# A change to a kernel

A Trainium2 kernel in raw Bass. Each change is traced through the code before it is run; then its result is given, and at the end why.

## The inputs

From the reference program:

~~~python
kernel_name = 'mk_conv_seq_d4_conv_nhwc768_r4_d43897'
~~~

The reference program's inputs, by name, type and shape:

~~~text
x: float32 [4, 16, 16, 192]
L0_conv_norm1_scale: float32 [192]
L0_conv_norm1_bias: float32 [192]
L0_conv_qkv_w: float32 [192, 576]
L0_conv_qkv_b: float32 [576]
L0_conv_rel_pos_h: float32 [27, 16]
L0_conv_rel_pos_w: float32 [27, 16]
L0_conv_proj_w: float32 [192, 192]
L0_conv_proj_b: float32 [192]
L0_conv_norm2_scale: float32 [192]
L0_conv_norm2_bias: float32 [192]
L0_conv_fc1_w: float32 [192, 768]
L0_conv_fc1_b: float32 [768]
L0_conv_fc2_w: float32 [768, 192]
L0_conv_fc2_b: float32 [192]
L1_conv_w1: float32 [8, 24, 24, 2]
L1_conv_b1: float32 [8, 24, 2]
L1_conv_w2: float32 [8, 24, 24, 2]
L1_conv_b2: float32 [8, 24, 2]
L2_conv_ln1_w: float32 [192]
L2_conv_ln1_b: float32 [192]
L2_conv_qkv_w: float32 [192, 576]
L2_conv_qkv_b: float32 [576]
L2_conv_proj_w: float32 [192, 192]
L2_conv_proj_b: float32 [192]
L2_conv_rel_pos_h: float32 [27, 16]
L2_conv_rel_pos_w: float32 [27, 16]
L2_conv_ln2_w: float32 [192]
L2_conv_ln2_b: float32 [192]
L2_conv_fc1_w: float32 [192, 768]
L2_conv_fc1_b: float32 [768]
L2_conv_fc2_w: float32 [768, 192]
L2_conv_fc2_b: float32 [192]
L3_conv_w1: float32 [2, 8, 24, 24]
L3_conv_b1: float32 [2, 8, 24]
L3_conv_w2: float32 [2, 8, 24, 24]
L3_conv_b2: float32 [2, 8, 24]
~~~

## The kernel

This version passes the check below. Parts that the changes do not touch are left out, as marked.

~~~python
from contextlib import ExitStack
import numpy as np
import concourse.bass as bass
from concourse import mybir
F32 = mybir.dt.float32
ALU = mybir.AluOpType
ACT = mybir.ActivationFunctionType
AX = mybir.AxisListType.X
IMAGES, SIDE, CH = 4, 16, 192
WIN = 14
EDGE = SIDE - WIN
PLACES = SIDE * SIDE
TOKENS = IMAGES * PLACES
TILES = TOKENS // 128
HALF = CH // 2
HEADS, HD = 12, 16
QUADS = HEADS // 4
GROUP = HALF // HD
HID = 4 * CH
HID_TILES = HID // 128
CODES = 2 * IMAGES
BIAS_ROW = 4 * HD
CODE_ROW = BIAS_ROW + 2 * WIN
AUG = CODE_ROW + CODES
PAD_RIGHT = WIN * (WIN - EDGE)
PAD_LOW = PAD_RIGHT + EDGE * (WIN - EDGE)
KEYS = TOKENS + PAD_RIGHT + PAD_LOW
HW_ROWS = WIN // 2
HALF_WIN = HW_ROWS * WIN
MAIN = IMAGES * WIN * WIN
RIGHT = IMAGES * WIN * EDGE
LOW = IMAGES * EDGE * SIDE
BIG = 1e30
HALF_COLS = SIDE // 2 + 1
MODES = SIDE * HALF_COLS
MCHUNK = MODES // 2
LAMBDA = 0.01
EPS = (1e-6, 1e-5)
def _places():
    h, w = np.divmod(np.arange(PLACES), SIDE)
    return h, w
# ... lines 42 to 45 left out
        at = b * PLACES + np.arange(PLACES)
# ... lines 47 to 62 left out
def _query_codes():
    out = np.zeros((CODES, TOKENS), np.float32)
    for b in range(IMAGES):
        out[b, MAIN + b * WIN * EDGE:MAIN + (b + 1) * WIN * EDGE] = 1.0
        for r in range(EDGE):
            at = MAIN + RIGHT + (EDGE * b + r) * SIDE
            out[b, at:at + WIN] = 1.0
            out[IMAGES + b, at + WIN:at + SIDE] = 1.0
    return out
# ... lines 72 to 99 left out
PROJ = []
# ... lines 101 to 103 left out
PROJ += [("v", 0, 0, "act"), ("v", 1, 0, "dve"), ("v", 2, 0, "act"), ("v", 3, 0, "dve"), ("v", 4, 0, "dve")]
def taken_out(j):
    who = PROJ[j][3]
    return who, sum(p[3] == who for p in PROJ[:j + 1])
def job(kind, group, part):
    return [p[:3] for p in PROJ].index((kind, group, part))
UNITS = [(b, h) for b in range(IMAGES) for h in range(HEADS)]
UNITS += [(IMAGES + s, 4 * q + n) for q in range(QUADS) for s in range(2) for n in range(4)]
N_UNITS = len(UNITS)
RING = 3
P_RING = 4
T_RING = 6
TURN_LAG = 3
PV_LAG = 4
def o_job(u):
    b, h = UNITS[u]
    return min(b, IMAGES) * QUADS + h // 4
LAST = [max(u // 4 for u in range(N_UNITS) if o_job(u) == j) for j in range((IMAGES + 1) * QUADS)]
def turned_by(u):
    return ("dve", (u + 3) // 3) if u % 3 == 0 else ("act", u - u // 3)
class Named:
    pass
def build(nc, t, out):
    ctx = ExitStack()
    with ctx:
        def sb(name, shape):
            return ctx.enter_context(nc.sbuf_tensor(name, shape, F32))
        def sem(name):
            return ctx.enter_context(nc.semaphore(name))
        m = Named()
        m.bank = [ctx.enter_context(nc.psum_tensor(f"bank{i}", [128, 512], F32)) for i in range(8)]
        m.qaug = sb("qaug", [128, HEADS, TOKENS])
        m.kaug = sb("kaug", [AUG, QUADS, KEYS])
        m.x = sb("x_tok", [128, IMAGES, 2, CH])
        m.xb = sb("x_plus_bias", [128, IMAGES, 2, CH])
        m.yT = sb("yT", [HALF, 2, TOKENS])
        m.norm_q = sb("norm_or_q", [128, 2 * TOKENS])
        m.xn = m.norm_q[:, 0:TILES * CH].rearrange("p (i c) -> p i c", c=CH)
        m.qW = m.norm_q[0:HALF, :].rearrange("p (a n) -> p a n", a=2)
        m.probs = sb("probs", [128, P_RING, 4 * HALF_WIN])
        m.probsT = sb("probsT", [128, T_RING, 4 * HALF_WIN])
        m.v = sb("v_padded", [128, 2 * IMAGES + 2, HEADS, 32])
        m.stats = sb("stats", [128, TILES, 6])
        m.meanvar = sb("meanvar", [128, TILES, 2])
        m.var, m.std, m.rstd = (sb(n, [128, TILES]) for n in ("var_eps", "std", "rstd"))
        m.negmax = sb("negmax", [128, P_RING, 2])
        m.sums = sb("sums", [128, P_RING, 2])
        m.recip = sb("recip", [128, P_RING, 2])
        m.qb4 = sb("qb4", [HALF, 2, 2])
        m.yW = m.probsT[0:HALF].rearrange("p a n -> p (a n)")[:, 0:2 * TOKENS].rearrange("p (a n) -> p a n", a=2)
        arena = sb("arena", [128, 9216])
        def carve(base, at, rows, *dims):
            n = int(np.prod(dims))
            view = base[0:rows, at:at + n]
            names = "abcde"[:len(dims)]
            if len(dims) > 1:
                view = view.rearrange(f"p ({' '.join(names)}) -> p {' '.join(names)}",
                                      **{k: d for k, d in zip(names, dims)})
            return view, at + n
        m.qT, at = carve(arena, 0, HALF, 2, TOKENS)
        m.kT, at = carve(arena, at, HALF, 2, KEYS)
        m.relhT, at = carve(arena, at, GROUP * WIN, 2, TOKENS)
        m.relwT, at = carve(arena, at, GROUP * WIN, 2, TOKENS)
        m.oT, at = carve(arena, 0, 128, QUADS, TOKENS)
        m.hidT, _ = carve(arena, at, 128, HID_TILES, TOKENS)
        m.xf, at = carve(arena, 0, HALF, 2, 2, IMAGES * MODES)
        m.o2, at = carve(arena, at, MCHUNK, 2, 2, IMAGES, CH)
        m.clip1, at = carve(arena, at, MCHUNK, 2, 2 * CH)
        m.o1, at = carve(arena, at, HALF + 1, 2, 2, IMAGES * MODES)
        m.mix, at = carve(arena, 0, 128, 4, 2, CH)
        m.ef, at = carve(arena, at, 128, 2, 2, CH)
        m.hpart, at = carve(arena, at, 128, 2, 2 * CH)
        m.z, at = carve(arena, at, HALF, 2, 2, IMAGES, MODES)
        m.an, at = carve(arena, at, HALF, 2, IMAGES * MODES)
        m.ak, at = carve(arena, at, HALF, 2, IMAGES * MODES)
        qflat = m.qaug[:, :, :].rearrange("p a b -> p (a b)")
        m.o1n, at = carve(qflat, 0, HALF, 2, 2, IMAGES * MODES)
        m.o2k, at = carve(qflat, at, HALF, 2, IMAGES * MODES)
        m.s, at = carve(qflat, at, HALF, 2, IMAGES * MODES)
        m.clip3, at = carve(qflat, at, HALF, 2, IMAGES * MODES)
        m.hs, at = carve(qflat, at, HALF, 2, 4, MODES)
        m.hef, at = carve(qflat, at, HALF, 2, 2, MODES)
        m.gb, at = carve(qflat, at, MCHUNK, 2, 2, IMAGES, CH)
        c = {name: sb(name, list(t[name].shape))
             for name in ("space_fwd", "flip", "inverse", "chan_fwd", "chan_back", "ident")}
        c["space_back"] = c["inverse"]
        w = [{}, {}]
        ATT = ("vecs", "qkv", "rel", "cols", "rows", "proj", "fc1", "fc2")
        for l in range(2):
            for name in ATT:
                shared = l == 1 and name in ("qkv", "proj", "fc1", "fc2")
                w[l][name] = w[0][name] if shared else sb(f"{name}{l}", list(t[f"{name}{l}"].shape))
        f1, f3 = Named(), Named()
        f1.w1 = sb("f1_w1", [HALF, 3, 2, HALF])
        f1.b1 = sb("f1_b1", [HALF, 2, 2])
        f1.w2 = sb("f1_w2", [HALF + 1, 3, 2, HALF])
        f3.w = sb("f3_w", [HALF, 2, 2, 2 * HALF])
        f3.mixw = sb("f3_mixw", [HALF, 2, 2, 2 * HALF])
        f3.b = sb("f3_b", [HALF, 2, 2, 2])
        x_loaded = [sem(f"x_loaded{b}") for b in range(IMAGES)]
# ... lines 204 to 211 left out
        def stage(name, takers="act dve"):
            s = Named()
            s.pe = sem(f"{name}_pe")
            s.act = sem(f"{name}_act") if "act" in takers else None
            s.dve = sem(f"{name}_dve") if "dve" in takers else None
            return s
# ... lines 218 to 234 left out
        A = [attention_sems(0), attention_sems(1)]
# ... lines 236 to 245 left out
        def raster(ap):
            return ap.rearrange("k (b r w) -> k b r w", b=IMAGES, r=SIDE)
        def main(ap):
            return ap[:, 0:MAIN].rearrange("k (b r w) -> k b r w", b=IMAGES, r=WIN)
        def right(ap):
            return ap[:, MAIN:MAIN + RIGHT].rearrange("k (b r w) -> k b r w", b=IMAGES, r=WIN)
        def low(ap):
            return ap[:, MAIN + RIGHT:TOKENS].rearrange("k (b r w) -> k b r w", b=IMAGES, r=EDGE)
        def to_window_order(copy, dst, src, lo, hi):
            top = min(hi, WIN)
            copy(main(dst)[:, :, lo:top], src[:, :, 0:top - lo, 0:WIN])
            last = copy(right(dst)[:, :, lo:top], src[:, :, 0:top - lo, WIN:SIDE])
            return copy(low(dst), src[:, :, top - lo:hi - lo, :]) if hi > WIN else last
        def window(ap, s):
            return raster(ap)[:, :, 0:WIN, WIN:SIDE] if s == 0 else raster(ap)[:, :, WIN:SIDE, :]
        EDGE_TOKENS = (RIGHT, LOW)
        EDGE_AT = (MAIN, MAIN + RIGHT)
        EDGE_PADS = ((TOKENS, PAD_RIGHT), (TOKENS + PAD_RIGHT, PAD_LOW))
        def turned_size(u):
            b = UNITS[u][0]
            return (HALF_WIN, 4 * HALF_WIN) if b < IMAGES else (EDGE_TOKENS[b - IMAGES], EDGE_TOKENS[b - IMAGES])
        def wait_for(eng, st, who, n):
            eng.wait_ge(st.act if who == "act" else st.dve, n)
        KEY_PIECES = (((0, 0, 3), (1, 4, 5)), ((1, 6, 7), (2, 8, 11)))
        AUG_LANDED = [16 * (3 * 4 + sum(p[0] == quad for g in KEY_PIECES for p in g)) for quad in range(QUADS)]
        block = ctx.enter_context(nc.Block())
        @block.sync
        def _(sp):
            x_dram = t["x"].rearrange("b h w c -> b (h w) c").rearrange("b (t p) c -> b p t c", p=128)
            for b in range(IMAGES):
                sp.dma_start(m.x[:, b], x_dram[b]).then_inc(x_loaded[b], 16)
            sp.dma_start(c["ident"][:, :], t["ident"]).then_inc(ident_loaded, 16)
            def load(l, name, s):
                sp.dma_start(w[l][name][:], t[f"{name}{l}"]).then_inc(s, 16)
            for name in ("vecs", "qkv", "rel"):
                load(0, name, A[0].loaded[name])
            sp.dma_start(m.kaug[BIAS_ROW:AUG], t["key_rows"].unsqueeze(1).broadcast_to([AUG - BIAS_ROW, QUADS, KEYS]))\
              .then_inc(aug_rows_loaded, 16)
            sp.dma_start(m.qaug[CODE_ROW:AUG], t["query_codes"].unsqueeze(1).broadcast_to([CODES, HEADS, TOKENS]))\
              .then_inc(aug_rows_loaded, 16)
            sp.wait_ge(q_zeroed, 1)
            for name in ("rows", "cols", "proj", "fc1", "fc2"):
                load(0, name, A[0].loaded["late"])
            sp.dma_start(f1.w1[:, 0:2], t["f1_w1"]).then_inc(spectral_loaded, 16)
            sp.dma_start(f1.w2[:, 0:2], t["f1_w2"]).then_inc(spectral_loaded, 16)
            sp.dma_start(f1.b1[:], t["f1_b1"]).then_inc(spectral_loaded, 16)
            sp.dma_start(f3.w[:], t["f3_w"]).then_inc(spectral_loaded, 16)
            sp.dma_start(f3.b[:], t["f3_b"]).then_inc(spectral_loaded, 16)
            for name in ("space_fwd", "flip", "inverse", "chan_fwd", "chan_back"):
                sp.dma_start(c[name][:], t[name]).then_inc(spectral_loaded, 16)
            load(1, "vecs", A[1].loaded["vecs"])
            load(1, "rel", A[1].loaded["rel"])
            for name in ("rows", "cols"):
                load(1, name, A[1].loaded["late"])
            for l in range(2):
                s = A[l]
                if l == 1:
                    sp.wait_ge(A[0].proj_in.pe, len(PROJ))
                    load(1, "qkv", s.loaded["qkv"])
                    sp.wait_ge(A[0].out_proj.pe, IMAGES)
                    load(1, "proj", s.loaded["late"])
                    sp.wait_ge(A[0].fc1.pe, 2 * HID_TILES)
                    load(1, "fc1", s.loaded["late"])
                    sp.wait_ge(A[0].fc2.pe, IMAGES)
                    load(1, "fc2", s.loaded["late"])
                for g in range(2):
                    for kind in ("q", "k", "rel_h", "rel_w"):
                        if kind == "q":
                            sp.wait_ge(s.q_ordered, g + 1)
                        else:
                            wait_for(sp, s.proj_in, *taken_out(job(kind, g, 1)))
                        if kind == "k":
                            sp.wait_ge(s.kpad_set, g + 1)
                            for quad, first, last in KEY_PIECES[g]:
                                sp.dma_start(m.kaug[HD * (first % 4):HD * (last % 4 + 1), quad, :],
                                             m.kT[HD * (first % GROUP):HD * (last % GROUP + 1), g]).then_inc(s.aug[quad], 16)
                            continue
                        for n in range(GROUP):
                            head = GROUP * g + n
                            if kind == "q":
                                lo = HD * (head % 4)
                                sp.dma_start(m.qaug[lo:lo + HD, head, :], m.qW[HD * n:HD * (n + 1), g]).then_inc(s.aug[head // 4], 16)
                            else:
                                lo, src = (BIAS_ROW, m.relhT) if kind == "rel_h" else (BIAS_ROW + WIN, m.relwT)
                                sp.dma_start(m.qaug[lo:lo + WIN, head, :], src[n:GROUP * WIN:GROUP, g]).then_inc(s.aug[head // 4], 16)
                if l == 1:
                    sp.wait_ge(S1.inv.pe, IMAGES)
                    sp.dma_start(c["space_back"][:], t["space_back"]).then_inc(space_back_loaded, 16)
            out_dram = out.rearrange("b h w c -> b (h w) c").rearrange("b (t p) c -> b p t c", p=128)
            for b in range(IMAGES):
                sp.wait_ge(S3.inv.dve, b + 1)
                sp.dma_start(out_dram[b], m.xb[:, b]).then_inc(stored, 16)
            sp.wait_ge(stored, 16 * IMAGES)
        @block.gpsimd
        def _(pool):
            pool.memset(m.qaug[0:BIAS_ROW], 0.0).then_inc(q_zeroed, 1)
            pool.memset(m.v[:], 0.0).then_inc(v_zeroed, 1)
            def attention(l, x_ready):
                s = A[l]
                pool.wait_ge(s.loaded["vecs"], 16)
                for g in range(2):
                    if l == 1 and g == 0:
                        pool.wait_ge(S1.inv.pe, IMAGES)
                        pool.wait_ge(S1.inv.dve, IMAGES)
                    pool.tensor_copy(m.kT[:, g, TOKENS:KEYS], w[l]["vecs"][:, 6 + g:7 + g].broadcast_to([HALF, KEYS - TOKENS]))\
                        .then_inc(s.kpad_set, 1)
                pool.wait_ge(s.ln[0].act, 2)
                pool.wait_ge(s.ln[0].dve, 2)
                for half in range(2):
                    to_window_order(pool.tensor_copy, m.yW[:, half], raster(m.yT[:, half]), 0, SIDE).then_inc(s.y_ordered, 1)
                for g in range(2):
                    wait_for(pool, s.proj_in, *taken_out(job("q", g, 1)))
                    to_window_order(pool.tensor_copy, m.qW[:, g], raster(m.qT[:, g]), 0, SIDE).then_inc(s.q_ordered, 1)
                pool.wait_ge(s.loaded["late"], 16 * 5)
                for b in range(IMAGES):
                    x_ready(pool, b)
                    pool.tensor_tensor(m.xb[:, b], m.x[:, b], w[l]["rows"][:, 0:1].broadcast_to([128, 2, CH]), ALU.add)\
                        .then_inc(s.bias_added, 1)
                for b in range(IMAGES):
                    pool.wait_ge(s.out_proj.dve, b + 1)
                    pool.tensor_tensor(m.xb[:, b], m.x[:, b], w[l]["rows"][:, 1:2].broadcast_to([128, 2, CH]), ALU.add)\
                        .then_inc(s.bias_added, 1)
            attention(0, lambda eng, b: eng.wait_ge(x_loaded[b], 16))
            pool.wait_ge(spectral_loaded, 16 * 10)
            pool.tensor_scalar(f1.w1[:, 2], f1.w1[:, 1], -1.0, None, ALU.mult).then_inc(weights_mixed, 1)
            pool.tensor_scalar(f1.w2[0:HALF, 2], f1.w2[0:HALF, 1], -1.0, None, ALU.mult).then_inc(weights_mixed, 1)
            pool.tensor_tensor(f3.mixw[:, :, 0], f3.w[:, :, 0], f3.w[:, :, 1], ALU.add).then_inc(weights_mixed, 1)
            pool.tensor_tensor(f3.mixw[:, :, 1], f3.w[:, :, 0], f3.w[:, :, 1], ALU.subtract).then_inc(weights_mixed, 1)
            pool.wait_ge(weights_mixed, 4)
            pool.tensor_scalar(f3.mixw[:], f3.mixw[:], 0.5, None, ALU.mult).then_inc(weights_mixed, 1)
            attention(1, lambda eng, b: eng.wait_ge(S1.inv.dve, b + 1))
        @block.tensor
        def _(pe):
            mm = nc.tensor.matmul
            def turn_norm(s, ln, bank0):
                for g in range(2):
                    for half in range(2):
                        pe.wait_ge(ln.done, 4 * g + 4)
                        for i in range(4):
                            last = nc.tensor.transpose(m.bank[bank0 + 2 * g + half][0:HALF, 128 * i:128 * (i + 1)],
                                                       m.xn[:, 4 * g + i, HALF * half:HALF * (half + 1)], c["ident"][:])
                        last.then_inc(ln.pe, 1)
            def attention(l):
# ... lines 389 to 391 left out
                turn_norm(s, s.ln[0], 0)
                pe.wait_ge(s.loaded["qkv"], 16)
                pe.wait_ge(s.loaded["rel"], 16)
                for j, (kind, g, part, _) in enumerate(PROJ):
                    if j >= 4:
# ... lines 397 to 415 left out
                    else:
                        pe.wait_ge(s.y_ordered, 2)
                        for tile in range(2):
                            n = HALF_WIN if g < IMAGES else EDGE_TOKENS[tile]
                            at = HALF_WIN * (2 * g + tile) if g < IMAGES else EDGE_AT[tile]
                            for half in range(2):
                                last = mm(bank[0:n, CH * tile:CH * (tile + 1)], m.yW[:, half, at:at + n], wl["qkv"][:, half, 2 * CH:3 * CH],
                                          start=half == 0, stop=half == 1)
                    last.then_inc(s.proj_in.pe, 1)
                if l == 0:
                    pe.wait_ge(aug_rows_loaded, 16 * 2)
                for step in range(N_UNITS + PV_LAG):
                    if step < N_UNITS:
                        b, h = UNITS[step]
                        if step >= RING:
                            pe.wait_ge(s.probs, step - RING + 1)
                        if step < HEADS and h % 4 == 0:
                            pe.wait_ge(s.aug[h // 4], AUG_LANDED[h // 4])
                        q, k = m.qaug[0:AUG, h], m.kaug[:, h // 4, 0:TOKENS]
                        bank = m.bank[step % RING]
                        if b < IMAGES:
                            keys = raster(k)[:, b, 0:WIN, 0:WIN]
                            for part in range(2):
                                at = HALF_WIN * (2 * b + part)
                                last = mm(bank[0:HALF_WIN, 2 * HALF_WIN * part:2 * HALF_WIN * (part + 1)], q[:, at:at + HALF_WIN], keys,
                                          start=True, stop=True)
                        else:
                            e = b - IMAGES
                            n, (pad_at, pads) = EDGE_TOKENS[e], EDGE_PADS[e]
                            asking = q[:, EDGE_AT[e]:EDGE_AT[e] + n]
                            mm(bank[0:n, 0:n], asking, window(k, e), start=True, stop=True)
                            last = mm(bank[0:n, n:n + pads], asking, m.kaug[:, h // 4, pad_at:pad_at + pads], start=True, stop=True)
                        last.then_inc(s.scores, 1)
                    if TURN_LAG <= step < N_UNITS + TURN_LAG:
                        u = step - TURN_LAG
                        b, h = UNITS[u]
                        if u == 0:
                            pe.wait_ge(s.proj_in.act, taken_out(job("v", 2, 0))[1])
                            pe.wait_ge(s.proj_in.dve, taken_out(job("v", 4, 0))[1])
                        pe.wait_ge(s.normed, u + 1)
                        if u >= RING:
                            wait_for(pe, s.turn, *turned_by(u - RING))
                        bank = m.bank[RING + u % RING]
                        if b < IMAGES:
                            for key in range(2):
                                for part in range(2):
                                    at = HALF_WIN * (2 * key + part)
                                    src = m.probs[0:HALF_WIN, u % P_RING, HALF_WIN * (2 * part + key):HALF_WIN * (2 * part + key + 1)]
                                    last = nc.tensor.transpose(bank[0:HALF_WIN, at:at + HALF_WIN], src, c["ident"][0:HALF_WIN, 0:HALF_WIN])
                        else:
                            n = EDGE_TOKENS[b - IMAGES]
                            last = nc.tensor.transpose(bank[0:n, 0:n], m.probs[0:n, u % P_RING, 0:n], c["ident"][0:n, 0:n])
                        last.then_inc(s.turn.pe, 1)
                    if step >= PV_LAG and (step - PV_LAG) % 4 == 3:
                        burst = (step - PV_LAG) // 4
                        units = range(4 * burst, 4 * burst + 4)
                        j = o_job(4 * burst)
                        for who in ("act", "dve"):
                            wait_for(pe, s.turn, who, max(turned_by(u)[1] for u in units if turned_by(u)[0] == who))
                        if j >= 2 and o_job(4 * burst - 1) != j:
                            pe.wait_ge(s.oT_out, j - 1)
                        e = UNITS[4 * burst][0] - IMAGES
                        for key in range(2 if e < 0 else 1):
                            for u in units:
                                b, h = UNITS[u]
                                n, keys, at, cols = ((HALF_WIN, 2 * b + key, 0, 2 * HALF_WIN) if e < 0 else
                                                     (EDGE_TOKENS[e], 2 * IMAGES + e, EDGE_AT[e] - MAIN, EDGE_TOKENS[e]))
                                last = mm(m.bank[6 + j % 2][32 * (h % 4):32 * (h % 4) + 32, at:at + cols], m.v[0:n, keys, h],
                                          m.probsT[0:n, u % T_RING, cols * key:cols * (key + 1)], start=key == 0, stop=key == 1 or e >= 0)
                        last.then_inc(s.pv, 1)
                pe.wait_ge(s.oT_out, len(LAST))
                pe.wait_ge(s.loaded["late"], 16 * 5)
                for b in range(IMAGES):
                    for tile in range(2):
                        for quad in range(QUADS):
                            at = PLACES * b + 128 * tile
                            last = mm(m.bank[b][:, CH * tile:CH * (tile + 1)], m.oT[:, quad, at:at + 128], wl["proj"][:, quad],
                                      start=quad == 0, stop=quad == QUADS - 1)
                    last.then_inc(s.out_proj.pe, 1)
                turn_norm(s, s.ln[1], 4)
                for j in range(2 * HID_TILES):
# ... lines 497 to 502 left out
                    else:
                        pe.wait_ge(s.fc1.act, j - 3)
                    for half in range(2):
                        last = mm(m.bank[j % 4][:, :], wl["fc1"][:, half, 128 * hid:128 * (hid + 1)], m.yT[:, half, 512 * g:512 * (g + 1)],
                                  start=half == 0, stop=half == 1)
                    last.then_inc(s.fc1.pe, 1)
                for b in range(IMAGES):
                    pe.wait_ge(s.fc1.act, HID_TILES * (b // 2 + 1))
                    for tile in range(2):
                        at = PLACES * b + 128 * tile
                        for hid in range(HID_TILES):
                            last = mm(m.bank[4 + b][:, CH * tile:CH * (tile + 1)], m.hidT[:, hid, at:at + 128], wl["fc2"][:, hid],
                                      start=hid == 0, stop=hid == HID_TILES - 1)
                    last.then_inc(s.fc2.pe, 1)
            def spectral1():
                pe.wait_ge(spectral_loaded, 16 * 10)
                for j in range(8):
                    b, half = divmod(j, 2)
                    pe.wait_ge(A[0].fc2.dve, b + 1)
                    if j >= 4:
                        wait_for(pe, S1.fwd, ("act", "dve")[j % 2], (j - 4) // 2 + 1)
# ... lines 524 to 560 left out
            def spectral3():
                for b in range(IMAGES):
                    pe.wait_ge(A[1].fc2.dve, b + 1)
                    for half in range(2):
                        for tile in range(2):
# ... lines 566 to 639 left out
        def _(act):
            run = nc.scalar.activation
            def take_norm(wl, ln, bank0, col):
                for g in range(2):
                    act.wait_ge(ln.var, g + 1)
                    run(m.std[:, 4 * g:4 * g + 4], m.var[:, 4 * g:4 * g + 4], ACT.Sqrt).then_inc(ln.std, 1)
                for g in range(2):
                    act.wait_ge(ln.pe, 2 * g + 1)
                    run(m.yT[:, 0, 512 * g:512 * (g + 1)], m.bank[bank0 + 2 * g][0:HALF, :], ACT.Identity,
                        scale=wl["vecs"][:, col:col + 1], bias=wl["vecs"][:, col + 2:col + 3]).then_inc(ln.act, 1)
            def attention(l):
                s, wl = A[l], w[l]
                act.wait_ge(s.loaded["vecs"], 16)
                take_norm(wl, s.ln[0], 0, 0)
                act.wait_ge(s.qb_scaled, 1)
                act.wait_ge(s.loaded["late"], 16 * 5)
                for j, (kind, g, part, who) in enumerate(PROJ):
                    if who != "act":
# ... lines 658 to 663 left out
                    elif kind == "rel_h":
                        ins = to_window_order(lambda dst, src: run(dst, src, ACT.Copy), m.relhT[:, g],
                                              bank[0:GROUP * WIN, :].rearrange("k (r b w) -> k b r w", r=8, b=IMAGES), 8 * part, 8 * part + 8)
                    else:
                        if l == 0 and g == 0:
                            act.wait_ge(v_zeroed, 1)
                        ins = run(m.v[0:HALF_WIN, 2 * g:2 * g + 2, :, 0:HD],
                                  bank[0:HALF_WIN, 0:2 * CH].rearrange("k (t h c) -> k t h c", t=2, c=HD), ACT.Copy)
                    ins.then_inc(s.proj_in.act, 1)
                for step in range(N_UNITS + PV_LAG + 1):
                    if step < N_UNITS:
                        b, h = UNITS[step]
                        act.wait_ge(s.max, step + 1)
                        if step >= P_RING:
                            act.wait_ge(s.turn.pe, step - P_RING + 1)
                        bank, slot = m.bank[step % RING], step % P_RING
                        if b < IMAGES:
                            for part in range(2):
                                cols = slice(2 * HALF_WIN * part, 2 * HALF_WIN * (part + 1))
                                ins = run(m.probs[0:HALF_WIN, slot, cols], bank[0:HALF_WIN, cols], ACT.Exp,
                                          bias=m.negmax[0:HALF_WIN, slot, part:part + 1], accum_out=m.sums[0:HALF_WIN, slot, part:part + 1])
                        else:
                            e = b - IMAGES
                            n, keys = EDGE_TOKENS[e], EDGE_TOKENS[e] + EDGE_PADS[e][1]
                            ins = run(m.probs[0:n, slot, 0:keys], bank[0:n, 0:keys], ACT.Exp, bias=m.negmax[0:n, slot, 0:1],
                                      accum_out=m.sums[0:n, slot, 0:1])
                        ins.then_inc(s.probs, 1)
                    if TURN_LAG <= step < N_UNITS + TURN_LAG and turned_by(step - TURN_LAG)[0] == "act":
                        u = step - TURN_LAG
                        act.wait_ge(s.turn.pe, u + 1)
                        if u >= T_RING:
                            act.wait_ge(s.pv, (u - T_RING) // 4 + 1)
                        n, cols = turned_size(u)
                        run(m.probsT[0:n, u % T_RING, 0:cols], m.bank[RING + u % RING][0:n, 0:cols], ACT.Copy).then_inc(s.turn.act, 1)
                    for j, burst in enumerate(LAST):
                        if step == 4 * burst + 3 + PV_LAG + 1:
                            act.wait_ge(s.pv, burst + 1)
                            bank, o = m.bank[6 + j % 2], m.oT[:, j % QUADS]
                            bias = wl["cols"][:, HID_TILES + j % QUADS:HID_TILES + j % QUADS + 1]
                            if j < IMAGES * QUADS:
                                ins = run(raster(o)[:, j // QUADS, 0:WIN, 0:WIN], bank[:, 0:2 * HALF_WIN].rearrange("k (r w) -> k r w", r=WIN),
                                          ACT.Identity, bias=bias)
                            else:
                                run(window(o, 0), bank[:, 0:RIGHT].rearrange("k (b r w) -> k b r w", b=IMAGES, r=WIN), ACT.Identity, bias=bias)
                                ins = run(window(o, 1), bank[:, RIGHT:RIGHT + LOW].rearrange("k (b r w) -> k b r w", b=IMAGES, r=EDGE),
                                          ACT.Identity, bias=bias)
                            ins.then_inc(s.oT_out, 1)
                take_norm(wl, s.ln[1], 4, 10)
                for j in range(2 * HID_TILES):
                    g, hid = divmod(j, HID_TILES)
                    act.wait_ge(s.fc1.pe, j + 1)
                    run(m.hidT[:, hid, 512 * g:512 * (g + 1)], m.bank[j % 4][:, :], ACT.Gelu, bias=wl["cols"][:, hid:hid + 1])\
                        .then_inc(s.fc1.act, 1)
            def spectral1():
                for j in range(0, 8, 2):
                    b, half = divmod(j, 2)
                    act.wait_ge(S1.fwd.pe, j + 1)
                    run(m.xf[:, half, :, MODES * b:MODES * (b + 1)], m.bank[j % 4][0:HALF, 0:2 * MODES].rearrange("k (a n) -> k a n", a=2),
                        ACT.Copy, scale=1.0 / SIDE).then_inc(S1.fwd.act, 1)
                for j in range(0, 8, 2):
                    g, half = j // 4, j // 2 % 2
                    act.wait_ge(S1.mlp1.pe, j + 1)
                    run(m.o1[0:HALF, half, 0, 2 * MODES * g:2 * MODES * (g + 1)], m.bank[4 + j % 4][0:HALF, 0:2 * MODES], ACT.Relu,
                        bias=f1.b1[:, 0, half:half + 1]).then_inc(S1.mlp1.act, 1)
            def spectral3():
# ... lines 729 to 732 left out
                for j in range(8):
# ... lines 734 to 737 left out
                    if mix == 3:
                        dst = m.hpart[0:HALF, half, 0:2 * MODES]
                        run(dst, m.bank[j % 4][0:HALF, 0:2 * MODES], ACT.Copy).then_inc(S3.fwd.act, 1)
                    else:
                        run(m.z[:, half, :, 2 * mix], m.bank[j % 4][0:HALF, 0:2 * MODES].rearrange("k (a n) -> k a n", a=2), ACT.Copy)\
                            .then_inc(S3.fwd.act, 1)
                for j in (0, 2):
                    act.wait_ge(S3.chan.pe, j + 1)
                    run(m.ak[:, j // 2, 0:2 * MODES], m.bank[4 + j][0:HALF, 0:2 * MODES], ACT.Copy).then_inc(S3.chan.act, 1)
                for j in range(0, 8, 2):
                    half, g = j // 4, j // 2 % 2
# ... lines 749 to 756 left out
                for j in range(8):
# ... lines 758 to 762 left out
                    if mix == 3:
                        run(m.hpart[0:MCHUNK, chunk, :], bank, ACT.Copy).then_inc(S3.back.act, 1)
                    else:
                        run(m.gb[:, :, chunk, 2 * mix], bank.rearrange("k (a n) -> k a n", a=2), ACT.Copy).then_inc(S3.back.act, 1)
            attention(0)
            spectral1()
# ... lines 769 to 771 left out
        def _(dve):
            def normalise(ln, x_ready, eps):
                for g in range(2):
# ... lines 775 to 781 left out
                    dve.wait_ge(ln.mean, 4 * g + 4)
                    dve.tensor_scalar(m.var[:, 4 * g:4 * g + 4], m.meanvar[:, 4 * g:4 * g + 4, 1], eps, None, ALU.add).then_inc(ln.var, 1)
                    dve.wait_ge(ln.std, g + 1)
                    dve.reciprocal(m.rstd[:, 4 * g:4 * g + 4], m.std[:, 4 * g:4 * g + 4]).then_inc(ln.rstd, 1)
                    dve.wait_ge(ln.rstd, g + 1)
                    for i in range(4 * g, 4 * g + 4):
                        dve.tensor_scalar(m.xn[:, i], m.x[:, i // 2, i % 2], m.meanvar[:, i, 0:1], m.rstd[:, i:i + 1],
                                          ALU.subtract, ALU.mult).then_inc(ln.done, 1)
            def take_norm(wl, ln, bank0, col):
                for g in range(2):
                    dve.wait_ge(ln.pe, 2 * g + 2)
                    dve.tensor_scalar(m.yT[:, 1, 512 * g:512 * (g + 1)], m.bank[bank0 + 2 * g + 1][0:HALF, :],
                                      wl["vecs"][:, col + 1:col + 2], wl["vecs"][:, col + 3:col + 4], ALU.mult, ALU.add).then_inc(ln.dve, 1)
            def attention(l, x_ready):
                s, wl = A[l], w[l]
                normalise(s.ln[0], x_ready, EPS[l])
                dve.wait_ge(s.loaded["vecs"], 16)
                dve.tensor_scalar(m.qb4[:, l], wl["vecs"][:, 4:6], HD ** -0.5, None, ALU.mult).then_inc(s.qb_scaled, 1)
                take_norm(wl, s.ln[0], 0, 0)
                for j, (kind, g, part, who) in enumerate(PROJ):
# ... lines 802 to 815 left out
                    else:
                        for e in range(2):
                            n = EDGE_TOKENS[e]
                            ins = dve.tensor_copy(m.v[0:n, 2 * IMAGES + e, :, 0:HD],
                                                  bank[0:n, CH * e:CH * (e + 1)].rearrange("k (h c) -> k h c", c=HD))
                    ins.then_inc(s.proj_in.dve, 1)
                for step in range(N_UNITS + TURN_LAG):
                    if 1 <= step < N_UNITS + 1:
                        u = step - 1
                        n, parts = turned_size(u)[0], 2 if UNITS[u][0] < IMAGES else 1
                        dve.wait_ge(s.probs, u + 1)
                        dve.reciprocal(m.recip[0:n, u % P_RING, 0:parts], m.sums[0:n, u % P_RING, 0:parts]).then_inc(s.recip, 1)
                    if step < N_UNITS:
                        b, h = UNITS[step]
                        dve.wait_ge(s.scores, step + 1)
                        bank, slot = m.bank[step % RING], step % P_RING
                        if b < IMAGES:
                            ins = dve.tensor_reduce(m.negmax[0:HALF_WIN, slot], bank[0:HALF_WIN, 0:4 * HALF_WIN].rearrange("k (a n) -> k a n", a=2),
                                                    AX, ALU.max, negate=True)
                        else:
                            n, keys = EDGE_TOKENS[b - IMAGES], EDGE_TOKENS[b - IMAGES] + EDGE_PADS[b - IMAGES][1]
                            ins = dve.tensor_reduce(m.negmax[0:n, slot, 0:1], bank[0:n, 0:keys], AX, ALU.max, negate=True)
                        ins.then_inc(s.max, 1)
                    if 1 <= step < N_UNITS + 1:
                        dve.wait_ge(s.recip, u + 1)
                        cols = 2 * HALF_WIN if parts == 2 else turned_size(u)[1]
                        n = turned_size(u)[0]
                        for part in range(parts):
                            p = m.probs[0:n, u % P_RING, cols * part:cols * (part + 1)]
                            ins = dve.tensor_scalar(p, p, m.recip[0:n, u % P_RING, part:part + 1], None, ALU.mult)
                        ins.then_inc(s.normed, 1)
                    if step >= TURN_LAG and turned_by(step - TURN_LAG)[0] == "dve":
                        u = step - TURN_LAG
                        dve.wait_ge(s.turn.pe, u + 1)
                        if u >= T_RING:
                            dve.wait_ge(s.pv, (u - T_RING) // 4 + 1)
                        n, cols = turned_size(u)
                        dve.tensor_copy(m.probsT[0:n, u % T_RING, 0:cols], m.bank[RING + u % RING][0:n, 0:cols]).then_inc(s.turn.dve, 1)
                for b in range(IMAGES):
                    dve.wait_ge(s.out_proj.pe, b + 1)
                    dve.wait_ge(s.bias_added, b + 1)
                    dve.tensor_tensor(m.x[:, b], m.bank[b][:, 0:2 * CH].rearrange("k (t c) -> k t c", t=2), m.xb[:, b], ALU.add)\
                       .then_inc(s.out_proj.dve, 1)
                normalise(s.ln[1], lambda b: dve.wait_ge(s.out_proj.dve, b + 1), EPS[l])
                take_norm(wl, s.ln[1], 4, 10)
                for b in range(IMAGES):
                    dve.wait_ge(s.fc2.pe, b + 1)
                    dve.wait_ge(s.bias_added, IMAGES + b + 1)
                    dve.tensor_tensor(m.x[:, b], m.bank[4 + b][:, 0:2 * CH].rearrange("k (t c) -> k t c", t=2), m.xb[:, b], ALU.add)\
                       .then_inc(s.fc2.dve, 1)
            def spectral1():
                dve.memset(m.o1[HALF:HALF + 1, :, 0], 1.0).then_inc(o1_ones_set, 1)
                for j in range(1, 8, 2):
                    b, half = divmod(j, 2)
                    dve.wait_ge(S1.fwd.pe, j + 1)
                    dve.tensor_scalar(m.xf[:, half, :, MODES * b:MODES * (b + 1)],
                                      m.bank[j % 4][0:HALF, 0:2 * MODES].rearrange("k (a n) -> k a n", a=2),
                                      1.0 / SIDE, None, ALU.mult).then_inc(S1.fwd.dve, 1)
                for j in range(1, 8, 2):
                    g, half = j // 4, j // 2 % 2
# ... lines 876 to 890 left out
            def unmix(dst, g, h, stage_sem):
                dve.tensor_tensor(dst(0, 1), g[0], h[1], ALU.add)
                dve.tensor_tensor(dst(1, 1), g[1], h[0], ALU.subtract)
                dve.tensor_tensor(dst(0, 3), g[0], h[1], ALU.subtract)
                dve.tensor_tensor(dst(1, 3), g[1], h[0], ALU.add).then_inc(stage_sem, 1)
            def spectral3():
                dve.wait_ge(A[1].fc2.dve, IMAGES)
                dve.tensor_tensor(m.mix[:, 2:4], m.x[:, 0:2], m.x[:, 2:4], ALU.subtract).then_inc(S3.mixed, 1)
                dve.tensor_tensor(m.ef[:], m.x[:, 0:2], m.x[:, 2:4], ALU.add).then_inc(S3.ef, 1)
# ... lines 900 to 942 left out
                for b in range(IMAGES):
                    dve.wait_ge(S3.inv.pe, b + 1)
                    dve.scalar_tensor_tensor(m.xb[:, b], m.bank[b][:, 0:2 * CH].rearrange("k (t c) -> k t c", t=2),
                                             1.0 / (TOKENS * CH), m.x[:, b], ALU.mult, ALU.add).then_inc(S3.inv.dve, 1)
            attention(0, lambda b: dve.wait_ge(x_loaded[b], 16))
            spectral1()
            attention(1, lambda b: dve.wait_ge(S1.inv.dve, b + 1))
            spectral3()
def _halves(v):
    return v.reshape(2, HALF).T
def _block_diagonal(blocks):
    n = blocks.shape[-1]
    out = np.zeros((HALF, 2, HALF), blocks.dtype)
    for i in range(8):
        lo = n * (i % 4)
        out[lo:lo + n, i // 4, lo:lo + n] = blocks[i]
    return out
# ... lines 960 to 972 left out
        cols = np.zeros((128, HID_TILES + QUADS), np.float32)
        cols[:, :HID_TILES] = g("fc1_b").reshape(HID_TILES, 128).T
        proj = np.zeros((128, QUADS, CH), np.float32)
# ... lines 976 to 997 left out
def kernel(**inputs):
# ... lines 999 to 1004 left out
    for name, a in laid.items():
        a = np.ascontiguousarray(a)
        arrays[f"in_{name}"] = a
        args[name] = nc.dram_tensor(f"in_{name}", a.shape, mybir.dt.from_np(a.dtype), kind="ExternalInput").ap()
    out = nc.dram_tensor("out", (IMAGES, SIDE, SIDE, CH), F32, kind="ExternalOutput").ap()
# ... lines 1010 to 1013 left out
~~~

## The check

Each version is built for the chip and then run in the instruction-level simulator with its race detector on. The run must end, and the outputs must be finite and agree with the reference within bounds. A version can fail by a data race, a semaphore race, a deadlock, NaN or inf, wrong values, a read of memory that it has not written, or a refusal by the build. The simulator fills memory that was never written with NaN and refuses most reads of bytes that still belong to an earlier tile.

## Change 1, to the kernel above

~~~diff
--- before.py
+++ after.py
@@ -110,11 +110,12 @@
 UNITS = [(b, h) for b in range(IMAGES) for h in range(HEADS)]
 UNITS += [(IMAGES + s, 4 * q + n) for q in range(QUADS) for s in range(2) for n in range(4)]
 N_UNITS = len(UNITS)
-RING = 3
+S_RING = 4
+TURN_RING = 3
 P_RING = 4
-T_RING = 6
+T_RING = 7
 TURN_LAG = 3
-PV_LAG = 4
+PV_LAG = 6
 def o_job(u):
     b, h = UNITS[u]
     return min(b, IMAGES) * QUADS + h // 4
@@ -132,6 +133,7 @@
             return ctx.enter_context(nc.semaphore(name))
         m = Named()
         m.bank = [ctx.enter_context(nc.psum_tensor(f"bank{i}", [128, 512], F32)) for i in range(8)]
+        m.o = m.bank[7][:, :].rearrange("p (a n) -> p a n", a=2)
         m.qaug = sb("qaug", [128, HEADS, TOKENS])
         m.kaug = sb("kaug", [AUG, QUADS, KEYS])
         m.x = sb("x_tok", [128, IMAGES, 2, CH])
@@ -191,7 +193,7 @@
         ATT = ("vecs", "qkv", "rel", "cols", "rows", "proj", "fc1", "fc2")
         for l in range(2):
             for name in ATT:
-                shared = l == 1 and name in ("qkv", "proj", "fc1", "fc2")
+                shared = l == 1 and name in ("qkv", "rows", "proj", "fc1", "fc2")
                 w[l][name] = w[0][name] if shared else sb(f"{name}{l}", list(t[f"{name}{l}"].shape))
         f1, f3 = Named(), Named()
         f1.w1 = sb("f1_w1", [HALF, 3, 2, HALF])
@@ -295,8 +297,7 @@
                 sp.dma_start(c[name][:], t[name]).then_inc(spectral_loaded, 16)
             load(1, "vecs", A[1].loaded["vecs"])
             load(1, "rel", A[1].loaded["rel"])
-            for name in ("rows", "cols"):
-                load(1, name, A[1].loaded["late"])
+            load(1, "cols", A[1].loaded["late"])
             for l in range(2):
                 s = A[l]
                 if l == 1:
@@ -304,6 +305,8 @@
                     load(1, "qkv", s.loaded["qkv"])
                     sp.wait_ge(A[0].out_proj.pe, IMAGES)
                     load(1, "proj", s.loaded["late"])
+                    sp.wait_ge(A[0].bias_added, 2 * IMAGES)
+                    load(1, "rows", s.loaded["late"])
                     sp.wait_ge(A[0].fc1.pe, 2 * HID_TILES)
                     load(1, "fc1", s.loaded["late"])
                     sp.wait_ge(A[0].fc2.pe, IMAGES)
@@ -356,6 +359,15 @@
                 for g in range(2):
                     wait_for(pool, s.proj_in, *taken_out(job("q", g, 1)))
                     to_window_order(pool.tensor_copy, m.qW[:, g], raster(m.qT[:, g]), 0, SIDE).then_inc(s.q_ordered, 1)
+                for u in range(N_UNITS):
+                    n, cols = turned_size(u)
+                    pool.wait_ge(s.recip, u + 1)
+                    p, by = m.probs[0:n, u % P_RING, 0:cols], m.recip[0:n, u % P_RING]
+                    if UNITS[u][0] < IMAGES:
+                        p = p.rearrange("k (a n) -> k a n", a=2)
+                        pool.tensor_tensor(p, p, by.unsqueeze(2).broadcast_to([n, 2, cols // 2]), ALU.mult).then_inc(s.normed, 1)
+                    else:
+                        pool.tensor_scalar(p, p, by[:, 0:1], None, ALU.mult).then_inc(s.normed, 1)
                 pool.wait_ge(s.loaded["late"], 16 * 5)
                 for b in range(IMAGES):
                     x_ready(pool, b)
@@ -427,12 +439,12 @@
                 for step in range(N_UNITS + PV_LAG):
                     if step < N_UNITS:
                         b, h = UNITS[step]
-                        if step >= RING:
-                            pe.wait_ge(s.probs, step - RING + 1)
+                        if step >= S_RING:
+                            pe.wait_ge(s.probs, step - S_RING + 1)
                         if step < HEADS and h % 4 == 0:
                             pe.wait_ge(s.aug[h // 4], AUG_LANDED[h // 4])
                         q, k = m.qaug[0:AUG, h], m.kaug[:, h // 4, 0:TOKENS]
-                        bank = m.bank[step % RING]
+                        bank = m.bank[step % S_RING]
                         if b < IMAGES:
                             keys = raster(k)[:, b, 0:WIN, 0:WIN]
                             for part in range(2):
@@ -453,9 +465,9 @@
                             pe.wait_ge(s.proj_in.act, taken_out(job("v", 2, 0))[1])
                             pe.wait_ge(s.proj_in.dve, taken_out(job("v", 4, 0))[1])
                         pe.wait_ge(s.normed, u + 1)
-                        if u >= RING:
-                            wait_for(pe, s.turn, *turned_by(u - RING))
-                        bank = m.bank[RING + u % RING]
+                        if u >= TURN_RING:
+                            wait_for(pe, s.turn, *turned_by(u - TURN_RING))
+                        bank = m.bank[S_RING + u % TURN_RING]
                         if b < IMAGES:
                             for key in range(2):
                                 for part in range(2):
@@ -480,7 +492,7 @@
                                 b, h = UNITS[u]
                                 n, keys, at, cols = ((HALF_WIN, 2 * b + key, 0, 2 * HALF_WIN) if e < 0 else
                                                      (EDGE_TOKENS[e], 2 * IMAGES + e, EDGE_AT[e] - MAIN, EDGE_TOKENS[e]))
-                                last = mm(m.bank[6 + j % 2][32 * (h % 4):32 * (h % 4) + 32, at:at + cols], m.v[0:n, keys, h],
+                                last = mm(m.o[32 * (h % 4):32 * (h % 4) + 32, j % 2, at:at + cols], m.v[0:n, keys, h],
                                           m.probsT[0:n, u % T_RING, cols * key:cols * (key + 1)], start=key == 0, stop=key == 1 or e >= 0)
                         last.then_inc(s.pv, 1)
                 pe.wait_ge(s.oT_out, len(LAST))
@@ -676,7 +688,7 @@
                         act.wait_ge(s.max, step + 1)
                         if step >= P_RING:
                             act.wait_ge(s.turn.pe, step - P_RING + 1)
-                        bank, slot = m.bank[step % RING], step % P_RING
+                        bank, slot = m.bank[step % S_RING], step % P_RING
                         if b < IMAGES:
                             for part in range(2):
                                 cols = slice(2 * HALF_WIN * part, 2 * HALF_WIN * (part + 1))
@@ -694,11 +706,11 @@
                         if u >= T_RING:
                             act.wait_ge(s.pv, (u - T_RING) // 4 + 1)
                         n, cols = turned_size(u)
-                        run(m.probsT[0:n, u % T_RING, 0:cols], m.bank[RING + u % RING][0:n, 0:cols], ACT.Copy).then_inc(s.turn.act, 1)
+                        run(m.probsT[0:n, u % T_RING, 0:cols], m.bank[S_RING + u % TURN_RING][0:n, 0:cols], ACT.Copy).then_inc(s.turn.act, 1)
                     for j, burst in enumerate(LAST):
                         if step == 4 * burst + 3 + PV_LAG + 1:
                             act.wait_ge(s.pv, burst + 1)
-                            bank, o = m.bank[6 + j % 2], m.oT[:, j % QUADS]
+                            bank, o = m.o[:, j % 2], m.oT[:, j % QUADS]
                             bias = wl["cols"][:, HID_TILES + j % QUADS:HID_TILES + j % QUADS + 1]
                             if j < IMAGES * QUADS:
                                 ins = run(raster(o)[:, j // QUADS, 0:WIN, 0:WIN], bank[:, 0:2 * HALF_WIN].rearrange("k (r w) -> k r w", r=WIN),
@@ -828,7 +840,7 @@
                     if step < N_UNITS:
                         b, h = UNITS[step]
                         dve.wait_ge(s.scores, step + 1)
-                        bank, slot = m.bank[step % RING], step % P_RING
+                        bank, slot = m.bank[step % S_RING], step % P_RING
                         if b < IMAGES:
                             ins = dve.tensor_reduce(m.negmax[0:HALF_WIN, slot], bank[0:HALF_WIN, 0:4 * HALF_WIN].rearrange("k (a n) -> k a n", a=2),
                                                     AX, ALU.max, negate=True)
@@ -836,21 +848,13 @@
                             n, keys = EDGE_TOKENS[b - IMAGES], EDGE_TOKENS[b - IMAGES] + EDGE_PADS[b - IMAGES][1]
                             ins = dve.tensor_reduce(m.negmax[0:n, slot, 0:1], bank[0:n, 0:keys], AX, ALU.max, negate=True)
                         ins.then_inc(s.max, 1)
-                    if 1 <= step < N_UNITS + 1:
-                        dve.wait_ge(s.recip, u + 1)
-                        cols = 2 * HALF_WIN if parts == 2 else turned_size(u)[1]
-                        n = turned_size(u)[0]
-                        for part in range(parts):
-                            p = m.probs[0:n, u % P_RING, cols * part:cols * (part + 1)]
-                            ins = dve.tensor_scalar(p, p, m.recip[0:n, u % P_RING, part:part + 1], None, ALU.mult)
-                        ins.then_inc(s.normed, 1)
                     if step >= TURN_LAG and turned_by(step - TURN_LAG)[0] == "dve":
                         u = step - TURN_LAG
                         dve.wait_ge(s.turn.pe, u + 1)
                         if u >= T_RING:
                             dve.wait_ge(s.pv, (u - T_RING) // 4 + 1)
                         n, cols = turned_size(u)
-                        dve.tensor_copy(m.probsT[0:n, u % T_RING, 0:cols], m.bank[RING + u % RING][0:n, 0:cols]).then_inc(s.turn.dve, 1)
+                        dve.tensor_copy(m.probsT[0:n, u % T_RING, 0:cols], m.bank[S_RING + u % TURN_RING][0:n, 0:cols]).then_inc(s.turn.dve, 1)
                 for b in range(IMAGES):
                     dve.wait_ge(s.out_proj.pe, b + 1)
                     dve.wait_ge(s.bias_added, b + 1)
~~~

### Trace

1. The diff in order.
 - Constants: RING splits into S_RING = 4 (scores) and TURN_RING = 3 (transposes). T_RING goes 6→7 and PV_LAG 4→6; P_RING stays 4.
 - `m.o` views bank 7 as two halves of 256 columns.
 - `rows` of layer 1 shares the tile of layer 0. SP loads it later, behind `A[0].bias_added >= 8`.
 - Pool gains a loop over the units that multiplies `m.probs` by `m.recip` and increments `s.normed`.
 - PE scores use banks 0–3, transposes banks 4–6, and PV writes `m.o[..., j % 2, ...]`, all in bank 7.
 - ACT and DVE follow the new banks. ACT drains O from `m.o[:, j % 2]`.
 - DVE loses its normalising block and the `s.recip` wait.

2. Space. `probsT` grows by 392·4 = 1568 bytes per partition. `rows1` goes away; its use as `[:, 0:1].broadcast_to([128, 2, CH])` and `[:, 1:2]` gives 2·192·4 = 1536 bytes. Net growth is 32 bytes. The shapes of several constants are in left-out lines, so the total cannot be formed; the growth is small. `yW` needs 2048 columns of 7·392 = 2744, so it fits.

3. Shared `rows`: can the new load overwrite data still being read? The only printed readers are the two Pool loops, which end with `bias_added` = 8, and SP waits for 8. For layer 1 the late loads are cols, proj, rows, fc1, fc2: five, so `16 * 5` still matches and Pool reads after it. SP's wait blocks nothing that Pool needs: Pool's second loop waits on `out_proj.dve`, which needs PE and Pool's first loop only. Closed.

4. Pool loop operands. For u = 0, n = 98 and cols = 392. `p` becomes [98, 2, 196], and `by` [98, 2] becomes [98, 2, 196]. This is the split that DVE had (196 columns per part). For an edge unit n = cols = 112 or 128, and the transpose reads exactly 0:n. All operands are SBUF, so the Trainium skill's PSUM page rule that GpSimd cannot touch PSUM is kept. The edge instruction uses a per-partition scalar `by[:, 0:1]`.

5. Ordering of probs, sums and recip. Pool waits `s.recip >= u + 1`. DVE's reciprocal waited `s.probs >= u + 1`, so exp u and its sums precede. PE's transpose waits `normed >= u + 1`. ACT's exp of u + 4 waits `turn.pe >= u + 1`, so slot u % 4 of probs and sums is free. DVE rewrites recip slot u % 4 after `probs >= u + 5`, which follows that same transpose. `negmax` of u + 4 is written after DVE waited `probs >= u + 4`, past exp u. Only Pool increments `normed` now. The removed DVE `recip` wait protected only the removed multiply. No consecutive Pool instruction reads another core's partitions here.

6. Score banks. PE step 4 waits `probs >= 1`, so exp 0 has read bank 0, and its max was before that. Bank 3 is new for scores: its previous printed use is `turn_norm(s, s.ln[0], 0)`, read by DVE's `take_norm`. The v jobs wait `y_ordered >= 2`, behind `ln[0].dve >= 2`. The bank of the PROJ jobs is left out, so which banks they hold is not shown; before u = 0 the waits `proj_in.act` and `proj_in.dve` cover the v jobs ahead of banks 4–7.

7. Transpose banks and the T ring. u = 3 waits for turned_by(0) before reusing bank 4. u = 7 in `probsT` slot 0 waits `pv >= 1`, and unit 0 is in burst 0. u = 10 in slot 3 waits pv ≥ 1, and unit 3 is in burst 0. u = 11 in slot 4 waits pv ≥ 2, and unit 4 is in burst 1. u = 71 waits (64)//4 + 1 = 17, and unit 64 is in burst 16. All exact.

8. Deadlock? Burst 0 is at PE step 9; the turn of u = 7 is at step 10, after it in program order. Burst 1 at step 13 needs turns 4–7, at ACT/DVE steps 7–10, and those need pv ≥ 1 only. ACT's drain of burst b is at step 4b + 10 and waits `pv >= b + 1`, from PE step 4b + 9, which needs nothing of ACT beyond exp 4b + 6 and turns to 4b + 3 (step 4b + 6). Last burst 17 is at PE step 77 of range(78); its ACT drain is at 78 of range(79). No cycle.

9. The O bank: columns and accumulation. A regular job uses 196 of 256 columns; the edge job uses 112 + 128 = 240. `start` clears written-bits of the whole bank × quadrant. Could job j + 1 damage job j? Every group of job j has finished before PE issues job j + 1, and the bits do not hold data. Values survive.

10. The O bank: simultaneous access. Previously the halves were banks 6 and 7. Now PE writes job j + 1 to bank 7 while ACT may drain job j from bank 7, in the same four quadrants. What orders these? The explicit wait is `if j >= 2 and o_job(4 * burst - 1) != j: pe.wait_ge(s.oT_out, j - 1)`. For job 1 there is no wait at all. For job 2, `oT_out >= 1` covers job 0 only, never job 1. Could other waits imply it?
 Take b = 0. ACT drains job 0 at its step 10, after exp 10 and after turn 7. PE writes job 1 at PE step 13. By then PE has waited `probs >= 10` (exp 9), `normed >= 11` (through recip and probs to exp 10), the turn of u = 7, and turns of 4–7. Each is an ACT instruction at or before turn 7 in step 10, and the drain comes last in that step. So no wait reaches the drain. The same holds for general b: exp 4b + 10 and turn 4b + 7 both come before the drain.

11. Does it count, since the bytes differ? The Trainium skill's PSUM page states that a TensorE write and a ScalarE read in one bank × quadrant at once raise `PSUM_COLLISION`, disjoint columns included, and that ordering must go by bank × quadrant. Each PV burst writes all four quadrants and the drain reads all 128 partitions. The reverse pair, PE job j before ACT's drain of j, is ordered by `pv`; job j + 1 is not ordered against it.

12. Timing. After exp 4b + 10, ACT does turn 4b + 7 if it is its share, then the drain. PE's path to the next burst goes through DVE reciprocal, Pool multiply of 392 elements, and transposes. The lengths are comparable, so an overlap is possible and not assured on one schedule; nothing in the code excludes it.

13. Weighing. Space, rings, the shared `rows`, Pool's operands and progress all close. One fault stands: bank 7 is written by PE for job j + 1 with no order against ACT's drain of job j, first between jobs 0 and 1 of layer 0. The forecast is a PSUM bank conflict reported as a data race. The doubt that remains is whether the detector works by bytes or by actual overlap only, in which case the values would agree.

Verdict before the run: it fails with a data race (chance of passing: 30 in 100).

### Result

The version failed with a data race.

~~~text
PsumBankConflict: PSUM bank conflict (core 0): PE WRITE(bank7) and the earlier Activation READ(bank7) both use PSUM bank 7, partitions 0-31, and nothing orders them: the earlier instruction is Activation instruction #48 and engine PE is only synchronized with Activation instructions through #47.
Prior Instruction I-3185 : ACT Activation wait:S[pv0]>=1 out=[dt.float32@arena_set:[[9216, 128], [16, 14], [1, 14]]] in=[dt.float32@bank7_set:[[512, 128], [1, 196]], dt.float32@cols0_set+6:[[9, 128], [1, 1]], 1, 0] func=ActivationFunctionType.Identity  update:S[oT_out0]++1
Current Instruction I-885 :  PE Matmult wait:S[turn0_dve]>=3 out=[dt.float32@bank7_set+256:[[512, 32], [1, 196]]] in=[dt.float32@probsT_set+1568:[[2744, 98], [1, 196]], dt.float32@v_padded_set+128:[[3840, 98], [1, 32]]] start_tensor_calc=True stop_tensor_calc=False tile_size=(128, 32) tile_position=(0, 0) 
~~~

## Trying a fix

Step 10 found it: Activation #48 is the drain of job 0 (`oT_out0`, columns 0 to 195), and PE's matmul at `bank7_set+256` opens job 1, synchronized only through #47. With one bank, opening job j must wait for `oT_out >= j`, from j = 1.

~~~diff
--- before.py
+++ after.py
@@ -485,6 +485,6 @@
                         for who in ("act", "dve"):
                             wait_for(pe, s.turn, who, max(turned_by(u)[1] for u in units if turned_by(u)[0] == who))
-                        if j >= 2 and o_job(4 * burst - 1) != j:
-                            pe.wait_ge(s.oT_out, j - 1)
+                        if j >= 1 and o_job(4 * burst - 1) != j:
+                            pe.wait_ge(s.oT_out, j)
                         e = UNITS[4 * burst][0] - IMAGES
                         for key in range(2 if e < 0 else 1):
~~~

Every drain now precedes the next job's first write to bank 7. A stall is the new risk: the drain after burst b is at ACT step 4b + 10 and needs PE work only through step 4b + 10, while the waiting burst is at 4b + 13, so there is no cycle. Edge jobs have adjacent bursts and drain after the second. No space is added. A fault hidden later in the run, or in left-out lines, remains possible. Chance of passing: 90 in 100.

The patched version passed the check.

The run confirms that the patch cures the fault: PE now opens each job in bank 7 after ACT's drain of the job just before. It gives up the overlap of that drain with the next job's first burst, in the same quadrants. Two O banks would keep it, but eight banks would then leave `S_RING` or `TURN_RING` one fewer. The patched version was not run on a chip.

## Why change 1 failed

The Trainium skill's PSUM page decides the case: two engines must be ordered by bank and 32-partition quadrant, not by bytes. Before the change, `m.bank[6 + j % 2]` kept adjacent jobs in different banks, so a wait that reached only job j - 2 was enough.

On a chip the page gives `PSUM_COLLISION` and mostly wrong read data if the two accesses overlap in time. Nothing in the failing version excludes the overlap; whether it occurs on a chip was not run.

The trace in hindsight. The forecast was right, for the real cause. Step 10 decided it, with step 11 supplying the rule by bank and quadrant.

Step 10 has one false detail: "turns of 4–7. Each is an ACT instruction". `turned_by(6)` is ("dve", 3), so DVE turns unit 6. The conclusion stands, since that turn does not follow the drain either. The step's general sentence shares the slip: for b = 2 turn 15 is DVE's as well, and it too does not wait for the drain.

The ring counts of step 7 and the step numbers of step 8 hold.

Step 2's size for `rows1` is inferred from use, and step 6 rests on left-out PROJ bank lines. Step 12's "comparable" lengths are a guess.

The result settles step 13's doubt: for two engines in one PSUM bank and quadrant the checker works by bank and by order, not by bytes. The patched version passes with the Pool loop, the rings, `m.o` and the shared `rows` unchanged.

To carry over. When double buffers that lived in two PSUM banks are folded into halves of one bank, recheck every wait that relied on the two banks: where both touch the same quadrant, the writes of the next job must be ordered against the drain of the job just before it, even though the columns are disjoint.
